# A change to a kernel

A Trainium2 kernel in Tile for eight cores. Each change is traced through the code before it is run; then its result is given, and at the end why.

## The inputs

From the reference program:

~~~python
kernel_name = 'mk_cond_resid_d2_seqx_r4_b4075b'
~~~

The reference program's inputs, by name, type and shape, before any split over the cores:

~~~text
x: bfloat16 [64, 64, 256]
cond_1024: bfloat16 [64, 256]
L0_cond_weight: bfloat16 [512, 512]
L0_cond_bias: bfloat16 [512]
L1_cond_gate_w: bfloat16 [768, 4]
L1_cond_gate_b: bfloat16 [4]
L1_cond_time_w: bfloat16 [256, 8]
L1_cond_time_b: bfloat16 [8]
L1_cond_ew1: bfloat16 [4, 256, 1024]
L1_cond_eb1: bfloat16 [4, 1024]
L1_cond_ew2: bfloat16 [4, 1024, 256]
L1_cond_eb2: bfloat16 [4, 256]
L1_cond_sw1: bfloat16 [256, 1024]
L1_cond_sb1: bfloat16 [1024]
L1_cond_sw2: bfloat16 [1024, 256]
L1_cond_sb2: bfloat16 [256]
~~~

## The kernel

This version passes the check below. Lines that stand in the diff are not repeated here, as marked.

~~~python
# ... lines 1 to 4 stand in the diff
F32 = mybir.dt.float32
# ... lines 6 to 101 stand in the diff
        nc.gpsimd.dma_start(out=tw[:], in_=ins["L1_cond_time_w"][:, :].rearrange("(k p) e -> p k e", p=128))
# ... lines 103 to 349 stand in the diff
~~~

## The check

Each version is built for the chip and then run in the instruction-level simulator with its race detector on. The run must end, and the outputs must be finite and agree with the reference within bounds. A version can fail by a data race, a semaphore race, a deadlock, NaN or inf, wrong values, a read of memory that it has not written, or a refusal by the build. The simulator fills memory that was never written with NaN and refuses most reads of bytes that still belong to an earlier tile. Tile gives a tile its slot at its first write; tiles of one tag take their slots in the order in which the code first writes them, while other ready work may be reordered; a deadlock over slots is found when the kernel is built.

## Change 1, to the kernel above

~~~diff
--- before.py
+++ after.py
@@ -1,4 +1,5 @@
 import numpy as np
+from contextlib import ExitStack
 import concourse.bass as bass
 from concourse import mybir
 BF = mybir.dt.bfloat16
@@ -6,96 +7,65 @@
 ALU = mybir.AluOpType
 ACT = mybir.ActivationFunctionType
 ENG = mybir.EngineType
+AX = mybir.AxisListType
 TB = 8
 T = 64
 U = 256
 E = 4
-GROUPS = [(0, 16), (16, 32), (32, 48), (48, 56), (56, 64)]
 HEAD = 21
+GROUPS = [(0, 11), (11, 21), (21, 32), (32, 42), (42, 49), (49, 56), (56, 64)]
+WINDOW = 560.0
+def live(g):
+    t0, t1 = GROUPS[g]
+    region = 0 if t1 <= HEAD else 1 if t1 <= 2 * HEAD else 2
+    return [[0, 1, 3], [0, 2, 3], [0, 1, 2, 3]][region], region
 def input_shard_spec():
     ax = ("core_a", "core_b", "hbm")
     return {"x": (ax, None, None), "cond_1024": (ax, None)}
-def group_experts(g):
-    t0, t1 = GROUPS[g]
-    res = []
-    for e in range(E):
-        lo, hi = {1: (HEAD, 2 * HEAD), 2: (0, HEAD)}.get(e, (0, 0))
-        dead = max(0, min(t1, hi) - max(t0, lo))
-        res.append("none" if dead == t1 - t0 else "all" if dead == 0 else "part")
-    return res
-def consts():
-    ng = len(GROUPS)
-    ident = np.eye(128, dtype=np.float32)
-    same = (np.arange(128)[:, None] % TB == np.arange(128)[None, :] % TB).astype(np.float32)
-    coef = np.zeros((128, ng, 12), np.float32)
-    mask = np.zeros((128, ng, E), np.float32)
-    for g, (t0, t1) in enumerate(GROUPS):
-        for p in range((t1 - t0) * TB):
-            t = t0 + p // TB
-            wrist = HEAD <= t < 2 * HEAD
-            head = t < HEAD
-            coef[p, g, 0:4] = 1.0 / 64
-            coef[p, g, 4:8] = 0.0 if wrist else 1.0 / 43
-            coef[p, g, 8:12] = 0.0 if head else 1.0 / 43
-            mask[p, g, :] = 1.0
-            mask[p, g, 1] = 0.0 if wrist else 1.0
-            mask[p, g, 2] = 0.0 if head else 1.0
-    return ident, same, coef, mask
 def kernel(tc, ins, outs):
     nc = tc.nc
     out = outs[0]
     ng = len(GROUPS)
-    ident_np, same_np, coef_np, mask_np = consts()
-    c_ident = nc.inline_tensor(ident_np, name="c_ident")
-    c_same = nc.inline_tensor(same_np, name="c_same")
-    c_coef = nc.inline_tensor(coef_np.reshape(128, -1), name="c_coef")
-    c_mask = nc.inline_tensor(mask_np.reshape(128, -1), name="c_mask")
-    from contextlib import ExitStack
     with ExitStack() as es:
         cp = es.enter_context(tc.sbuf_pool(name="const", bufs=1))
         wk = es.enter_context(tc.sbuf_pool(name="work", bufs=2))
-        yp = es.enter_context(tc.sbuf_pool(name="ys", bufs=1))
+        x = ins["x"]
+        xtok = cp.tile([128, 4, U], BF, name="xtok")
+        w0 = cp.tile([128, 4, 512], BF, name="w0")
+        w0d = ins["L0_cond_weight"][:, :].rearrange("(k p) n -> p k n", p=128)
+        h0 = cp.tile([128, U], BF, name="h0")
+        brow = cp.tile([128, 512], BF, name="brow")
+        rows = cp.tile([128, 128], BF, name="rows")
+        def load_x(g, eng):
+            eng.dma_start(out=xtok[:, g, :], in_=x[:, 16 * g:16 * g + 16, :].rearrange("b t u -> t b u"))
+        nc.sync.dma_start(out=w0[:, 2:4, :], in_=w0d[:, 2:4, :])
+        load_x(0, nc.scalar)
+        nc.sync.dma_start(out=w0[:, 0:2, :], in_=w0d[:, 0:2, :])
+        nc.vector.memset(h0[:], 0.0)
+        nc.scalar.dma_start(out=h0[0:TB, :], in_=ins["cond_1024"][:, :])
+        nc.vector.memset(brow[:], 0.0)
+        nc.vector.memset(brow[0:1, 0:256], 1.0)
+        nc.scalar.dma_start(out=brow[1:2, :], in_=ins["L0_cond_bias"][None, :])
         nc.scalar.preload_act_table_set("gelu_apprx_tanh_and_others")
         ident = cp.tile([128, 128], BF, name="ident")
-        nc.gpsimd.dma_start(out=ident[:], in_=c_ident[:, :])
-        xtok = cp.tile([128, 4, U], BF, name="xtok")
-        x = ins["x"]
-        for g in range(4):
-            eng = [nc.sync, nc.scalar][g % 2]
-            for tl in range(16):
-                pass
-            eng.dma_start(out=xtok[:, g, :], in_=x[:, 16 * g:16 * g + 16, :].rearrange("b t u -> t b u"))
-        h0 = cp.tile([TB, U], BF, name="h0")
-        nc.sync.dma_start(out=h0[:], in_=ins["cond_1024"][:, :])
-        w0 = cp.tile([128, 4, 512], BF, name="w0")
-        w0d = ins["L0_cond_weight"][:, :].rearrange("(k p) n -> p k n", p=128)
-        nc.sync.dma_start(out=w0[:, 0:2, :], in_=w0d[:, 0:2, :])
-        nc.scalar.dma_start(out=w0[:, 2:4, :], in_=w0d[:, 2:4, :])
-        brow = cp.tile([128, 512], BF, name="brow")
-        nc.vector.memset(brow[:], 0.0)
-        ones = cp.tile([128, 256], BF, name="ones")
-        nc.vector.memset(ones[:], 1.0)
-        nc.vector.memset(brow[0:1, 0:256], 1.0)
-        nc.sync.dma_start(out=brow[1:2, :], in_=ins["L0_cond_bias"][None, :])
-        eb1r = cp.tile([40, 128], BF, name="eb1r")
-        nc.sync.dma_start(out=eb1r[0:32, :], in_=ins["L1_cond_eb1"][:, :].rearrange("e (c p) -> (e c) p", p=128))
-        nc.sync.dma_start(out=eb1r[32:40, :], in_=ins["L1_cond_sb1"][:].rearrange("(c p) -> c p", p=128))
+        nc.gpsimd.memset(ident[:], 1.0)
+        nc.gpsimd.affine_select(out=ident[:], in_=ident[:], compare_op=ALU.is_equal, fill=0.0, base=0,
+                                pattern=[[-1, 128]], channel_multiplier=1)
+        ones = cp.tile([128, 384], BF, name="ones")
+        nc.gpsimd.memset(ones[:], 1.0)
+        for g in range(1, 4):
+            load_x(g, nc.sync)
+        nc.vector.memset(rows[:], 0.0)
+        nc.sync.dma_start(out=rows[0:32, :], in_=ins["L1_cond_eb1"][:, :].rearrange("e (c p) -> (e c) p", p=128))
+        nc.sync.dma_start(out=rows[32:40, :], in_=ins["L1_cond_sb1"][:].rearrange("(c p) -> c p", p=128))
+        nc.sync.dma_start(out=rows[40:48, :], in_=ins["L1_cond_eb2"][:, :].rearrange("e (c p) -> (e c) p", p=128))
+        nc.sync.dma_start(out=rows[48:50, :], in_=ins["L1_cond_sb2"][:].rearrange("(c p) -> c p", p=128))
         w1 = [cp.tile([128, 2, 1024], BF, name=f"w1_{e}") for e in range(5)]
         w2 = [cp.tile([128, 8, U], BF, name=f"w2_{e}") for e in range(5)]
-        def wsrc(e):
-            if e == 4:
-                return ins["L1_cond_sw1"][:, :], ins["L1_cond_sw2"][:, :]
-            return ins["L1_cond_ew1"][e, :, :], ins["L1_cond_ew2"][e, :, :]
         for e in (4, 0, 1, 3, 2):
-            a, b = wsrc(e)
+            a, b = (ins["L1_cond_sw1"][:, :], ins["L1_cond_sw2"][:, :]) if e == 4 else (ins["L1_cond_ew1"][e, :, :], ins["L1_cond_ew2"][e, :, :])
             nc.sync.dma_start(out=w1[e][:], in_=a.rearrange("(k p) n -> p k n", p=128))
             nc.sync.dma_start(out=w2[e][:], in_=b.rearrange("(k p) n -> p k n", p=128))
-        same = cp.tile([128, 128], BF, name="same")
-        nc.gpsimd.dma_start(out=same[:], in_=c_same[:, :])
-        coef = cp.tile([128, ng, 12], F32, name="coef")
-        nc.gpsimd.dma_start(out=coef[:].rearrange("p g c -> p (g c)"), in_=c_coef[:, :])
-        maskt = cp.tile([128, ng, E], F32, name="maskt")
-        nc.gpsimd.dma_start(out=maskt[:].rearrange("p g c -> p (g c)"), in_=c_mask[:, :])
         gw = cp.tile([128, 6, E], BF, name="gw")
         nc.gpsimd.dma_start(out=gw[:], in_=ins["L1_cond_gate_w"][:, :].rearrange("(a p) e -> p a e", p=128))
         tw = cp.tile([128, 2, 8], BF, name="tw")
@@ -103,247 +73,306 @@
         gb = cp.tile([128, 12], BF, name="gb")
         nc.gpsimd.dma_start(out=gb[:, 0:4], in_=ins["L1_cond_gate_b"][None, :].broadcast_to([128, 4]))
         nc.gpsimd.dma_start(out=gb[:, 4:12], in_=ins["L1_cond_time_b"][None, :].broadcast_to([128, 8]))
-        eb2 = cp.tile([128, 5, U], BF, name="eb2")
-        nc.gpsimd.dma_start(out=eb2[:, 0:4, :], in_=ins["L1_cond_eb2"][None, :, :].broadcast_to([128, 4, U]))
-        nc.gpsimd.dma_start(out=eb2[:, 4, :], in_=ins["L1_cond_sb2"][None, :].broadcast_to([128, U]))
         xT = cp.tile([128, 2, T * TB], BF, name="xT")
-        eb1T = cp.tile([128, 40], F32, name="eb1T")
         hT0 = cp.tile([128, 2, TB], BF, name="hT0")
-        with tc.psum_pool(name="pt", bufs=2) as pt:
-            for g in range(4):
-                p = pt.tile([128, 2, 128], BF, name="px")
-                for k in range(2):
-                    nc.tensor.transpose(p[:, k, :], xtok[:, g, k * 128:(k + 1) * 128], ident[:])
-                nc.vector.tensor_copy(xT[:, :, g * 128:(g + 1) * 128], p[:])
-            p = pt.tile([128, 2, TB], BF, name="px")
+        eb2T = cp.tile([128, 10], F32, name="eb2T")
+        D0 = [[cp.tile([128, 8, 4], F32, name=f"d0_{q}{i}") for i in range(2)] for q in range(2)]
+        D1 = [cp.tile([128, 16, 4], F32, name=f"d1_{i}") for i in range(2)]
+        hist = cp.tile([128, T, 16, 4], BF, name="hist")
+        x1T = [cp.tile([128, 2, (t1 - t0) * TB], BF, name=f"x1T{g}") for g, (t0, t1) in enumerate(GROUPS)]
+        base = cp.tile([128, 2, T * TB], BF, name="base")
+        ysb = [cp.tile([128, 2, T * TB], BF, name=f"y{e}") for e in range(E)]
+        prod = [cp.tile([128, 2, T * TB], BF, name=f"pr{e}") for e in range(E)]
+        Sg = [cp.tile([128, 16], F32, name=f"S{r}") for r in range(3)]
+        for q in range(2):
+            for i in range(2):
+                nc.gpsimd.memset(D0[q][i][:, :, 0], 0.0)
+                nc.gpsimd.memset(D0[q][i][:, :, 1], -1.0)
+                nc.gpsimd.memset(D0[q][i][:, :, 3], 1.0)
+        nc.gpsimd.memset(prod[2][:, :, 0:HEAD * TB], 0.0)
+        nc.gpsimd.memset(prod[1][:, :, HEAD * TB:2 * HEAD * TB], 0.0)
+        pR = es.enter_context(tc.psum_pool(name="pR", bufs=1))
+        ps = es.enter_context(tc.psum_pool(name="ps", bufs=2))
+        R = [[pR.tile([128, T, TB], F32, name=f"R{j}{q}") for q in range(2)] for j in range(2)]
+        def xpose(g):
+            p = ps.tile([128, 2, 128], BF, name="l2")
             for k in range(2):
-                nc.tensor.transpose(p[:, k, :], h0[:, k * 128:(k + 1) * 128], ident[0:TB, 0:TB])
-            nc.vector.tensor_copy(hT0[:], p[:])
-            p = pt.tile([128, 40], BF, name="px")
-            nc.tensor.transpose(p[:], eb1r[:], ident[0:40, 0:40])
-            nc.vector.tensor_copy(eb1T[:], p[:])
-        nc.vector.tensor_scalar(out=w0[:, 2:4, :], in0=w0[:, 2:4, :], scalar1=0.5, scalar2=None, op0=ALU.mult)
+                nc.tensor.transpose(p[:, k, :], xtok[:, g, k * 128:(k + 1) * 128], ident[:])
+            nc.vector.tensor_copy(xT[:, :, g * 128:(g + 1) * 128], p[:])
+        p = ps.tile([128, 2, 128], BF, name="l1")
+        for k in range(2):
+            nc.tensor.transpose(p[:, k, :], h0[:, k * 128:(k + 1) * 128], ident[:])
+        nc.vector.tensor_copy(hT0[:], p[:, :, 0:TB])
         H0 = cp.tile([128, 2, TB], BF, name="H0")
         nc.vector.tensor_scalar(out=H0[:], in0=hT0[:], scalar1=2.0, scalar2=None, op0=ALU.mult)
-        hneg = wk.tile([128, 16], F32, name="hneg")
-        nc.vector.tensor_scalar(out=hneg[:], in0=hT0[:].rearrange("p k b -> p (k b)"), scalar1=-1.0, scalar2=None, op0=ALU.mult)
-        ps = es.enter_context(tc.psum_pool(name="ps", bufs=2))
-        pg = es.enter_context(tc.psum_pool(name="pg", bufs=1))
-        GC = [[pg.tile([128, 32, 2, TB], F32, name=f"gc{h}{j}") for j in range(2)] for h in range(2)]
-        for half in range(2):
+        hflat = hT0[:].rearrange("p k b -> p (k b)")
+        nc.vector.tensor_copy(D1[0][:, :, 1:3], hflat[:, :, None].to_broadcast([128, 16, 2]))
+        nc.vector.tensor_scalar(out=w0[:, 2:4, :], in0=w0[:, 2:4, :], scalar1=0.5, scalar2=None, op0=ALU.mult)
+        xpose(0)
+        def pre(j, q, t0, t1, first):
+            o = R[j][q][:, t0:t1, :]
+            col = slice(j * 256 + q * 128, j * 256 + q * 128 + 128)
+            for i, (lhsT, rhs) in enumerate(((w0[:, 0, col], xT[:, 0, t0 * TB:t1 * TB]), (w0[:, 1, col], xT[:, 1, t0 * TB:t1 * TB]),
+                                             (brow[:, col], ones[:, 0:(t1 - t0) * TB]))):
+                nc.tensor.matmul(o, lhsT=lhsT, rhs=rhs, start=first and i == 0, stop=False, skip_group_check=True)
+        for q in range(2):
             for j in range(2):
-                first = True
-                for m in range(2):
-                    col = slice(j * 256 + m * 128, j * 256 + m * 128 + 128)
-                    o = GC[half][j][:, :, m, :]
-                    for lhsT, rhs in ((w0[:, 0, col], xT[:, 0, half * 256:half * 256 + 256]),
-                                      (w0[:, 1, col], xT[:, 1, half * 256:half * 256 + 256]),
-                                      (brow[:, col], ones[:])):
-                        nc.tensor.matmul(o, lhsT=lhsT, rhs=rhs, start=first, stop=False, skip_group_check=True)
-                        first = False
-        th = cp.tile([128, 16], F32, name="th")
-        nc.scalar.activation(out=th[:], in_=hT0[:].rearrange("p k b -> p (k b)"), func=ACT.Tanh, scale=0.5)
-        nc.vector.tensor_scalar(out=th[:], in0=th[:], scalar1=0.5, scalar2=0.5, op0=ALU.mult, op1=ALU.add)
-        silu = cp.tile([128, 2, 16, TB], BF, name="silu")
-        for k in range(2):
-            nc.vector.tensor_tensor(out=silu[:, k, :, :],
-                                    in0=th[:, None, k * TB:(k + 1) * TB].to_broadcast([128, 16, TB]),
-                                    in1=hT0[:, k, None, :].to_broadcast([128, 16, TB]), op=ALU.mult)
-        pm = ps.tile([128, 8], F32, name="l2")
-        for k in range(2):
-            nc.tensor.matmul(pm[:], lhsT=silu[:, k, :, :].rearrange("p t b -> p (t b)"), rhs=tw[:, k, :], start=(k == 0), stop=(k == 1))
-        smod = cp.tile([128, 8], F32, name="smod")
-        nc.vector.tensor_tensor(out=smod[:], in0=pm[:], in1=gb[:, 4:12], op=ALU.add)
-        nc.vector.tensor_scalar(out=smod[:, 0:4], in0=smod[:, 0:4], scalar1=1.0, scalar2=None, op0=ALU.add)
-        gbs = cp.tile([128, 4], F32, name="gbs")
-        nc.vector.tensor_tensor(out=gbs[:], in0=smod[:, 0:4], in1=gb[:, 0:4], op=ALU.mult)
-        nc.vector.tensor_tensor(out=smod[:, 4:8], in0=smod[:, 4:8], in1=gbs[:], op=ALU.add)
-        D0 = [cp.tile([128, 16, 3], F32, name=f"d0_{i}") for i in range(2)]
-        D1 = [cp.tile([128, 16, 3], F32, name=f"d1_{i}") for i in range(2)]
-        for d in D0:
-            nc.vector.memset(d[:, :, 0], 0.0)
-            nc.vector.memset(d[:, :, 2], 1.0)
-        hist = cp.tile([128, T, 16, 3], BF, name="hist")
-        x1T = [cp.tile([128, 2, 128], BF, name=f"x1T{g}") for g in range(ng)]
-        base = [yp.tile([128, U], F32, name=f"base{g}") for g in range(ng)]
-        ysb = [[yp.tile([128, U], BF, name=f"y{g}_{e}") for e in range(E)] for g in range(ng)]
-        gl = [yp.tile([128, 12], F32, name=f"gl{g}") for g in range(ng)]
-        glb = [yp.tile([128, 12], BF, name=f"glb{g}") for g in range(ng)]
-        kinds = [group_experts(g) for g in range(ng)]
-        act_q, dve_q = [], []
-        def ffn_items(g):
+                pre(j, q, 0, 16, True)
+        act_q, dve_q, pe_q = [], [], []
+        clock = [0]
+        def ffn(g):
             t0, t1 = GROUPS[g]
             n = (t1 - t0) * TB
-            order = [4] + [e for e in (0, 1, 3, 2) if kinds[g][e] != "none"]
-            items = []
-            hs = {}
-            st = {}
-            def l1(e, half):
-                def go():
-                    if half == 0:
-                        hs[e] = wk.tile([128, 8, 128], BF, name="hs", bufs=3)
-                    p1 = ps.tile([128, 4, 128], F32, name="l1")
-                    for c in range(4):
-                        cc = half * 4 + c
-                        for k in range(2):
-                            nc.tensor.matmul(p1[:, c, 0:n], lhsT=w1[e][:, k, cc * 128:cc * 128 + 128], rhs=x1T[g][:, k, 0:n],
-                                             start=(k == 0), stop=(k == 1))
-                        def gelu(c=c, cc=cc):
-                            nc.scalar.activation(out=hs[e][:, cc, 0:n], in_=p1[:, c, 0:n], func=ACT.Gelu_apprx_tanh,
-                                                 bias=eb1T[:, e * 8 + cc:e * 8 + cc + 1])
-                        act_q.append(gelu)
-                return go
-            def l2(e, c0, c1):
+            cpb = 8 if n <= 64 else 4
+            mm = max(27.0, n / 2.4 + 1)
+            hs, p1, p2, done = {}, {}, {}, {}
+            def l1(e, c0, c1):
                 def go():
                     if c0 == 0:
-                        st[e] = ps.tile([128, 268], F32, name="l2")
-                        if e == 4:
+                        hs[e] = wk.tile([128, 8, 128], BF, name="hs", bufs=3)
+                        done[e] = []
+                    if c0 % cpb == 0:
+                        p1[e] = ps.tile([128, cpb, n], F32, name="l1")
+                        r0 = e * 8 + c0
+                        nc.tensor.matmul(p1[e][:], lhsT=rows[:], rhs=ident[:, r0:r0 + cpb, None].to_broadcast([128, cpb, n]),
+                                         start=True, stop=False, skip_group_check=True)
+                    pt = p1[e]
+                    for c in range(c0, c1):
+                        for k in range(2):
+                            nc.tensor.matmul(pt[:, c % cpb, :], lhsT=w1[e][:, k, c * 128:c * 128 + 128], rhs=x1T[g][:, k, :],
+                                             start=False, stop=(k == 1), skip_group_check=True)
+                    if c1 % cpb == 0:
+                        b0 = c1 - cpb
+                        def gelu():
+                            nc.scalar.activation(out=hs[e][:, b0:b0 + cpb, 0:n], in_=pt[:], func=ACT.Gelu_apprx_tanh)
+                            done[e].append(clock[0])
+                        act_q.append((cpb * n * 0.84 + 55, gelu))
+                return (8 * mm + (cpb * n / 2.4 if c0 % cpb == 0 else 0), lambda: True, go)
+            def l2(e, m):
+                def ready():
+                    return len(done.get(e, ())) == 8 // cpb and done[e][-1] < clock[0]
+                def go():
+                    if m == 0:
+                        p2[e] = ps.tile([128, 2, n], F32, name="l2")
+                    pt = p2[e]
+                    for c in range(8):
+                        nc.tensor.matmul(pt[:, m, :], lhsT=w2[e][:, c, m * 128:m * 128 + 128], rhs=hs[e][:, c, 0:n], start=(c == 0), stop=(c == 7))
+                    if m == 1:
+                        def evac():
+                            s = slice(t0 * TB, t1 * TB)
                             for k in range(2):
-                                rhs = ig[:, k, :]
-                                nc.tensor.matmul(st[e][0:n, 0:140] if k == 0 else st[e][0:n, 128:268], lhsT=x1T[g][:, k, 0:n], rhs=rhs,
-                                                 start=(k == 0), stop=False, skip_group_check=True)
-                    p2 = st[e]
-                    o = p2[0:n, 0:280 if False else 256] if e != 4 else None
-                    for c in range(c0, c1):
-                        if e == 4:
-                            for hh in range(2):
-                                nc.tensor.matmul(p2[0:n, hh * 140:hh * 140 + 128], lhsT=hs[e][:, c, 0:n], rhs=w2[e][:, c, hh * 128:hh * 128 + 128],
-                                                 start=False, stop=(c == 7), skip_group_check=True)
-                        else:
-                            nc.tensor.matmul(o, lhsT=hs[e][:, c, 0:n], rhs=w2[e][:, c, :], start=(c == 0), stop=(c == 7))
-                    if c1 == 8:
-                        def evac():
-                            if e == 4:
-                                for hh in range(2):
-                                    nc.vector.tensor_tensor(out=base[g][0:n, hh * 128:hh * 128 + 128], in0=p2[0:n, hh * 140:hh * 140 + 128],
-                                                            in1=eb2[0:n, 4, hh * 128:hh * 128 + 128], op=ALU.add)
-                                nc.vector.tensor_tensor(out=glb[g][0:n, :], in0=p2[0:n, 128:140], in1=coef[0:n, g, :], op=ALU.mult)
-                            else:
-                                nc.vector.tensor_tensor(out=ysb[g][e][0:n, :], in0=p2[0:n, 0:256], in1=eb2[0:n, e, :], op=ALU.add)
+                                if e == 4:
+                                    nc.vector.scalar_tensor_tensor(out=base[:, k, s], in0=pt[:, k, :], scalar=eb2T[:, 8 + k:9 + k], in1=x1T[g][:, k, :],
+                                                                   op0=ALU.add, op1=ALU.add)
+                                else:
+                                    nc.vector.tensor_scalar(out=ysb[e][:, k, s], in0=pt[:, k, :], scalar1=eb2T[:, 2 * e + k:2 * e + k + 1], scalar2=None,
+                                                            op0=ALU.add)
                         dve_q.append(evac)
-                return go
-            prev = None
-            for e in order:
-                items.append([l1(e, 0)] + ([l2(prev, 0, 1)] if prev is not None else []))
-                items.append([l1(e, 1)] + ([l2(prev, 1, 2)] if prev is not None else []))
-                if prev is not None:
-                    items.append([l2(prev, 2, 8)])
-                prev = e
-            items.append([l2(prev, 0, 4)])
-            items.append([l2(prev, 4, 8)])
-            return items
-        ig = cp.tile([128, 2, 140], BF, name="ig")
-        nc.vector.tensor_copy(ig[:, 0, 0:128], ident[:])
-        nc.vector.tensor_copy(ig[:, 0, 128:140].rearrange("p (r e) -> p r e", e=E), gw[:, 0:6:2, :])
-        nc.vector.tensor_copy(ig[:, 1, 12:140], ident[:])
-        nc.vector.tensor_copy(ig[:, 1, 0:12].rearrange("p (r e) -> p r e", e=E), gw[:, 1:6:2, :])
-        pe_q = []
-        def flush(q, n):
-            for _ in range(min(n, len(q))):
-                q.pop(0)()
+                return (8 * mm, ready, go)
+            order = [4] + live(g)[0]
+            res = []
+            for i in range(len(order) + 1):
+                if i < len(order):
+                    res += [l1(order[i], 0, 4), l1(order[i], 4, 8)]
+                if i > 0:
+                    res += [l2(order[i - 1], 0), l2(order[i - 1], 1)]
+            return res
+        def run_pe(budget):
+            while pe_q and budget > 0 and pe_q[0][1]():
+                cost, _, go = pe_q.pop(0)
+                go()
+                budget -= cost
+            return budget
+        def run_act(n_ready, budget):
+            while act_q and n_ready > 0 and budget > 0:
+                cost, go = act_q.pop(0)
+                go()
+                n_ready -= 1
+                budget -= cost
+        def x1_of(g):
+            t0, t1 = GROUPS[g]
+            for k in range(2):
+                nc.vector.scalar_tensor_tensor(out=x1T[g][:, k, :].rearrange("p (t b) -> p t b", b=TB),
+                                               in0=hist[:, t0:t1, k * TB:(k + 1) * TB, 3], scalar=0.5,
+                                               in1=xT[:, k, t0 * TB:t1 * TB].rearrange("p (t b) -> p t b", b=TB),
+                                               op0=ALU.mult, op1=ALU.add)
+        seen = set()
+        def sums(g):
+            r = live(g)[1]
+            dst = Sg[r] if r not in seen else wk.tile([128, 16], F32, name="sg")
+            nc.vector.reduce_sum(dst[:].rearrange("p (k b) -> p k b", b=TB), x1T[g][:].rearrange("p k (t b) -> p k b t", b=TB), axis=AX.X)
+            if r in seen:
+                nc.vector.tensor_tensor(out=Sg[r][:], in0=Sg[r][:], in1=dst[:], op=ALU.add)
+            seen.add(r)
+        smod = cp.tile([128, 8, TB], F32, name="smod")
+        silu = cp.tile([128, 2, TB], BF, name="silu")
+        th = cp.tile([128, 16], F32, name="th")
+        def mod_act():
+            nc.scalar.activation(out=th[:], in_=hflat, func=ACT.Tanh, scale=0.5)
+        def mod_dve():
+            nc.vector.tensor_scalar(out=th[:], in0=th[:], scalar1=0.5, scalar2=0.5, op0=ALU.mult, op1=ALU.add)
+            nc.vector.tensor_tensor(out=silu[:].rearrange("p k b -> p (k b)"), in0=th[:], in1=hflat, op=ALU.mult)
+        def mod_pe():
+            pm = ps.tile([128, 8, TB], F32, name="l2")
+            for j in range(8):
+                for k in range(2):
+                    nc.tensor.matmul(pm[:, j, :], lhsT=tw[:, k, j:j + 1].to_broadcast([128, 128]), rhs=silu[:, k, :], start=(k == 0), stop=(k == 1))
+            def fin():
+                nc.vector.tensor_tensor(out=smod[:], in0=pm[:], in1=gb[:, 4:12, None].to_broadcast([128, 8, TB]), op=ALU.add)
+                nc.vector.tensor_scalar(out=smod[:, 0:4, :], in0=smod[:, 0:4, :], scalar1=1.0, scalar2=None, op0=ALU.add)
+                g2 = cp.tile([128, 4, TB], F32, name="g2")
+                nc.vector.tensor_tensor(out=g2[:], in0=smod[:, 0:4, :], in1=gb[:, 0:4, None].to_broadcast([128, 4, TB]), op=ALU.mult)
+                nc.vector.tensor_tensor(out=smod[:, 4:8, :], in0=smod[:, 4:8, :], in1=g2[:], op=ALU.add)
+            dve_q.append(fin)
+        def rows_pe():
+            pr = ps.tile([128, 128], BF, name="l1")
+            nc.tensor.transpose(pr[:], rows[:], ident[:])
+            dve_q.append(lambda: nc.vector.tensor_copy(eb2T[:], pr[:, 40:50]))
+        always = lambda: True
+        gend = {t1: g for g, (t0, t1) in enumerate(GROUPS)}
         with tc.manual_schedule(engines={ENG.PE, ENG.Activation, ENG.DVE}):
-            gend = {t1: g for g, (t0, t1) in enumerate(GROUPS)}
             for t in range(T):
-                half, tt = divmod(t, 32)
-                d0, d1 = D0[t % 2], D1[t % 2]
-                for j in range(2):
-                    for m in range(2):
-                        for k in range(2):
-                            if t == 0:
-                                rhs = H0[:, k, :]
-                            else:
-                                rhs = hist[:, t - 1, k * TB:(k + 1) * TB, 2]
-                            col = j * 256 + m * 128
-                            nc.tensor.matmul(GC[half][j][:, tt, m, :], lhsT=w0[:, 2 + k, col:col + 128], rhs=rhs,
+                clock[0] = t
+                par = t % 2
+                for k in range(2):
+                    rhs = H0[:, k, :] if t == 0 else hist[:, t - 1, k * TB:(k + 1) * TB, 3]
+                    for q in range(2):
+                        for j in range(2):
+                            col = j * 256 + q * 128
+                            nc.tensor.matmul(R[j][q][:, t, :], lhsT=w0[:, 2 + k, col:col + 128], rhs=rhs,
                                              start=False, stop=True, skip_group_check=True)
+                for q in range(2):
+                    nc.scalar.activation(out=D0[q][par][:, :, 2], in_=R[0][q][:, t, :], func=ACT.Tanh, scale=0.5)
+                    nc.scalar.activation(out=D1[par][:, q * TB:(q + 1) * TB, 0:4:3].rearrange("p i j -> p j i"),
+                                         in_=R[1][q][:, t, None, :].to_broadcast([128, 2, TB]), func=ACT.Tanh)
+                for q in range(2):
+                    nc.vector.tensor_tensor_scan(out=hist[:, t, q * TB:(q + 1) * TB, :].rearrange("p i j -> p (i j)"),
+                                                 data0=D0[q][par][:].rearrange("p i j -> p (i j)"),
+                                                 data1=D1[par][:, q * TB:(q + 1) * TB, :].rearrange("p i j -> p (i j)"),
+                                                 initial=0.0, op0=ALU.mult, op1=ALU.add)
+                if t + 1 < T:
+                    nc.vector.tensor_scalar(out=D1[1 - par][:, :, 1:3], in0=hist[:, t, :, 3:4].to_broadcast([128, 16, 2]), scalar1=0.5, scalar2=None,
+                                            op0=ALU.mult)
                 na, nd = len(act_q), len(dve_q)
-                if pe_q:
-                    for f in pe_q.pop(0):
-                        f()
-                nc.scalar.activation(out=d0[:, :, 1], in_=GC[half][0][:, tt, :, :].rearrange("p m b -> p (m b)"), func=ACT.Tanh, scale=-0.5)
-                nc.scalar.activation(out=d1[:, :, 0:3:2].rearrange("p i j -> p j i"),
-                                     in_=GC[half][1][:, tt, None, :, :].rearrange("p o m b -> p o (m b)").to_broadcast([128, 2, 16]), func=ACT.Tanh)
-                nc.vector.scalar_tensor_tensor(out=d1[:, :, 1], in0=d0[:, :, 1], scalar=1.0, in1=hneg[:], op0=ALU.subtract, op1=ALU.mult)
-                nc.vector.tensor_tensor_scan(out=hist[:, t, :, :].rearrange("p i j -> p (i j)"), data0=d0[:].rearrange("p i j -> p (i j)"),
-                                             data1=d1[:].rearrange("p i j -> p (i j)"), initial=0.0, op0=ALU.mult, op1=ALU.add)
-                hneg = wk.tile([128, 16], F32, name="hneg")
-                nc.vector.tensor_scalar(out=hneg[:], in0=hist[:, t, :, 2], scalar1=-0.5, scalar2=None, op0=ALU.mult)
-                flush(act_q, min(na, 3))
-                flush(dve_q, nd)
+                if 1 <= t <= 3:
+                    pe_q.append((300.0, always, lambda g=t: xpose(g)))
+                if 6 <= t <= 9:
+                    pe_q.append((480.0, always, lambda j=t % 2, q=(t - 6) // 2: pre(j, q, 16, 64, False)))
+                if t == 2:
+                    act_q.append((100, mod_act))
+                if t == 3:
+                    dve_q.append(mod_dve)
+                if t == 5:
+                    pe_q.append((430.0, always, mod_pe))
+                    pe_q.append((110.0, always, rows_pe))
+                run_pe(WINDOW)
+                run_act(na, 300)
+                for _ in range(nd):
+                    dve_q.pop(0)()
                 if t + 1 in gend:
                     g = gend[t + 1]
-                    t0, t1 = GROUPS[g]
-                    for k in range(2):
-                        nc.vector.scalar_tensor_tensor(out=x1T[g][:, k, 0:(t1 - t0) * TB].rearrange("p (t b) -> p t b", b=TB),
-                                                       in0=hist[:, t0:t1, k * TB:(k + 1) * TB, 2], scalar=0.5,
-                                                       in1=xT[:, k, t0 * TB:t1 * TB].rearrange("p (t b) -> p t b", b=TB),
-                                                       op0=ALU.mult, op1=ALU.add)
-                    pe_q += ffn_items(g)
-        print("left over PE items", len(pe_q), "act", len(act_q))
+                    x1_of(g)
+                    dve_q.append(lambda g=g: sums(g))
+                    pe_q += ffn(g)
+        print("left over PE ns", sum(i[0] for i in pe_q))
+        wv = cp.tile([128, E, TB], BF, name="wv")
+        def gate_pe():
+            ga = cp.tile([128, 3, 16], BF, name="ga")
+            c0 = cp.tile([128, 16], F32, name="c0")
+            nc.vector.tensor_tensor(out=c0[:], in0=Sg[0][:], in1=Sg[1][:], op=ALU.add)
+            nc.vector.tensor_scalar(out=c0[:], in0=c0[:], scalar1=1.0 / 64, scalar2=None, op0=ALU.mult)
+            nc.vector.scalar_tensor_tensor(out=ga[:, 0, :], in0=Sg[2][:], scalar=1.0 / 64, in1=c0[:], op0=ALU.mult, op1=ALU.add)
+            for r in range(2):
+                cr = cp.tile([128, 16], F32, name=f"cr{r}")
+                nc.vector.tensor_tensor(out=cr[:], in0=Sg[2][:], in1=Sg[r][:], op=ALU.add)
+                nc.vector.tensor_scalar(out=ga[:, 1 + r, :], in0=cr[:], scalar1=1.0 / 43, scalar2=None, op0=ALU.mult)
+            pz = ps.tile([128, E, TB], F32, name="l2")
+            for e in range(E):
+                for i in range(6):
+                    r, k = divmod(i, 2)
+                    nc.tensor.matmul(pz[:, e, :], lhsT=gw[:, i, e:e + 1].to_broadcast([128, 128]), rhs=ga[:, r, k * TB:(k + 1) * TB],
+                                     start=(i == 0), stop=(i == 5))
+            return pz
+        def gate_rest(pz):
+            V = nc.vector
+            z = cp.tile([128, E, TB], F32, name="z")
+            V.tensor_tensor(out=z[:], in0=pz[:], in1=smod[:, 0:4, :], op=ALU.mult)
+            V.tensor_tensor(out=z[:], in0=z[:], in1=smod[:, 4:8, :], op=ALU.add)
+            m = cp.tile([128, TB], F32, name="m")
+            V.reduce_max(m[:], z[:].rearrange("p e b -> p b e"), axis=AX.X)
+            d = cp.tile([128, E, TB], F32, name="d")
+            V.tensor_tensor(out=d[:], in0=z[:], in1=m[:, None, :].to_broadcast([128, E, TB]), op=ALU.subtract)
+            q = cp.tile([128, E, TB], F32, name="q")
+            nc.scalar.activation(out=q[:], in_=d[:], func=ACT.Tanh, scale=0.5)
+            rank = cp.tile([128, E, TB], F32, name="rank")
+            gt = cp.tile([128, E, E, TB], F32, name="gt")
+            for e in range(E):
+                if e > 0:
+                    V.tensor_tensor(out=gt[:, e, 0:e, :], in0=z[:, 0:e, :], in1=z[:, e:e + 1, :].to_broadcast([128, e, TB]), op=ALU.is_ge)
+                V.tensor_tensor(out=gt[:, e, e:E, :], in0=z[:, e:E, :], in1=z[:, e:e + 1, :].to_broadcast([128, E - e, TB]), op=ALU.is_gt)
+            V.reduce_sum(rank[:], gt[:].rearrange("p e j b -> p e b j"), axis=AX.X)
+            den = cp.tile([128, E, TB], F32, name="den")
+            V.tensor_scalar(out=den[:], in0=q[:], scalar1=-1.0, scalar2=1.0, op0=ALU.mult, op1=ALU.add)
+            V.reciprocal(den[:], den[:])
+            pr = cp.tile([128, E, TB], F32, name="pr")
+            V.scalar_tensor_tensor(out=pr[:], in0=q[:], scalar=1.0, in1=den[:], op0=ALU.add, op1=ALU.mult)
+            tot = cp.tile([128, TB], F32, name="tot")
+            V.reduce_sum(tot[:], pr[:].rearrange("p e b -> p b e"), axis=AX.X)
+            ws = cp.tile([128, E, TB], F32, name="ws")
+            V.scalar_tensor_tensor(out=ws[:], in0=rank[:], scalar=1.5, in1=pr[:], op0=ALU.is_lt, op1=ALU.mult)
+            s2 = cp.tile([128, TB], F32, name="s2")
+            V.reduce_sum(s2[:], ws[:].rearrange("p e b -> p b e"), axis=AX.X)
+            V.scalar_tensor_tensor(out=s2[:], in0=tot[:], scalar=1e-8, in1=s2[:], op0=ALU.mult, op1=ALU.add)
+            V.reciprocal(s2[:], s2[:])
+            V.tensor_tensor(out=wv[:], in0=ws[:], in1=s2[:, None, :].to_broadcast([128, E, TB]), op=ALU.mult)
+        mine = [cp.tile([128, U], BF, name=f"mine{b}") for b in range(4)]
+        every = [cp.tile([128, 8 * U], BF, name=f"every{b}") for b in range(4)]
+        regions = {0: [(0, 512)], 1: [(0, 168), (336, 512)], 2: [(168, 512)], 3: [(0, 512)]}
+        def products(b):
+            for e in range(E):
+                for lo, hi in regions[e]:
+                    lo, hi = max(lo, b * 128), min(hi, b * 128 + 128)
+                    if lo < hi:
+                        nt = (hi - lo) // TB
+                        v = lambda a: a[:, :, lo:hi].rearrange("p k (t b) -> p k t b", b=TB)
+                        nc.vector.tensor_tensor(out=v(prod[e]), in0=v(ysb[e]), in1=wv[:, e, None, None, :].to_broadcast([128, 2, nt, TB]), op=ALU.mult)
+        def combine(b):
+            po = ps.tile([128, U], F32, name="l2")
+            terms = [base] + prod
+            for k in range(2):
+                for i, a in enumerate(terms):
+                    lhsT = a[:, k, b * 128:(b + 1) * 128].rearrange("p (t b) -> p b t", b=TB)
+                    nc.tensor.matmul(po[:, k * 128:(k + 1) * 128], lhsT=lhsT, rhs=ident[:], start=(i == 0), stop=(i == len(terms) - 1))
+            nc.scalar.copy(mine[b][:], po[:])
         with tc.manual_schedule(engines={ENG.PE}):
-            while pe_q:
-                for f in pe_q.pop(0):
-                    f()
-                flush(act_q, 99)
-                flush(dve_q, 99)
-            plg = ps.tile([128, 4], F32, name="l2")
-            mm = [(g, r) for g in range(ng) for r in range(3)]
-            for i, (g, r) in enumerate(mm):
-                n = (GROUPS[g][1] - GROUPS[g][0]) * TB
-                nc.tensor.matmul(plg[:], lhsT=same[0:n, :], rhs=glb[g][0:n, r * 4:r * 4 + 4], start=(i == 0), stop=(i == len(mm) - 1))
-        z8 = cp.tile([128, 8], F32, name="z8")
-        nc.vector.memset(z8[:], -3.0e38)
-        z = z8[:, 0:4]
-        nc.vector.tensor_tensor(out=z, in0=plg[:], in1=smod[:, 0:4], op=ALU.mult)
-        nc.vector.tensor_tensor(out=z, in0=z, in1=smod[:, 4:8], op=ALU.add)
-        top = cp.tile([128, 8], F32, name="top")
-        nc.vector.max(out=top[:], in_=z8[:])
-        rep = cp.tile([128, 8], F32, name="rep")
-        key = cp.tile([128, 8], F32, name="key")
-        nc.vector.memset(key[:], 3.0e38)
-        nc.vector.tensor_copy(key[:, 0:2], top[:, 0:2])
-        nc.vector.match_replace(out=rep[:], in_to_replace=key[:], in_values=z8[:], imm_value=-3.3e38)
-        sel = cp.tile([128, 4], F32, name="sel")
-        nc.vector.tensor_tensor(out=sel[:], in0=rep[:, 0:4], in1=z, op=ALU.not_equal)
-        d = cp.tile([128, 4], F32, name="d")
-        nc.vector.tensor_scalar(out=d[:], in0=z, scalar1=top[:, 0:1], scalar2=None, op0=ALU.subtract)
-        q = cp.tile([128, 4], F32, name="q")
-        nc.scalar.activation(out=q[:], in_=d[:], func=ACT.Tanh, scale=0.5)
-        den = cp.tile([128, 4], F32, name="den")
-        nc.vector.tensor_scalar(out=den[:], in0=q[:], scalar1=-1.0, scalar2=1.0, op0=ALU.mult, op1=ALU.add)
-        nc.vector.reciprocal(den[:], den[:])
-        pr = cp.tile([128, 4], F32, name="pr")
-        nc.vector.scalar_tensor_tensor(out=pr[:], in0=q[:], scalar=1.0, in1=den[:], op0=ALU.add, op1=ALU.mult)
-        tot = cp.tile([128, 1], F32, name="tot")
-        nc.vector.reduce_sum(tot[:], pr[:], axis=mybir.AxisListType.X)
-        ws = cp.tile([128, 4], F32, name="ws")
-        nc.vector.tensor_tensor(out=ws[:], in0=pr[:], in1=sel[:], op=ALU.mult)
-        s2 = cp.tile([128, 1], F32, name="s2")
-        nc.vector.reduce_sum(s2[:], ws[:], axis=mybir.AxisListType.X)
-        nc.vector.scalar_tensor_tensor(out=s2[:], in0=tot[:], scalar=1e-8, in1=s2[:], op0=ALU.mult, op1=ALU.add)
-        nc.vector.reciprocal(s2[:], s2[:])
-        nc.vector.tensor_scalar(out=ws[:], in0=ws[:], scalar1=s2[:, 0:1], scalar2=None, op0=ALU.mult)
-        wg = cp.tile([128, ng, 4], F32, name="wg")
-        for g in range(ng):
-            nc.vector.tensor_tensor(out=wg[:, g, :], in0=ws[:], in1=maskt[:, g, :], op=ALU.mult)
-        mine = [yp.tile([128, U], BF, name=f"mine{g}") for g in range(ng)]
-        every = [yp.tile([128, 8, U], BF, name=f"every{g}") for g in range(ng)]
-        for g in range(ng):
-            n = (GROUPS[g][1] - GROUPS[g][0]) * TB
-            act = [e for e in range(E) if kinds[g][e] != "none"]
-            for i, e in enumerate(act):
-                o = mine[g] if i == len(act) - 1 else base[g]
-                nc.vector.scalar_tensor_tensor(out=o[0:n, :], in0=ysb[g][e][0:n, :], scalar=wg[0:n, g, e:e + 1], in1=base[g][0:n, :],
-                                               op0=ALU.mult, op1=ALU.add)
-        with tc.collective(replica_groups=[list(range(8))], shared_outs=[e[:] for e in every], sems=ng) as cc:
-            for g in range(ng):
-                n = (GROUPS[g][1] - GROUPS[g][0]) * TB
-                cc.remote_dma_broadcast_einops(every[g][0:n, :, :], mine[g][0:n, :], remote_sem=cc.sems[g], repeat="R p f -> S p R f")
-            for g in range(ng):
-                cc.wait_inc(cc.sems[g], 16, acquire=[every[g][:]])
-        for g in range(ng):
-            t0, t1 = GROUPS[g]
-            n = (t1 - t0) * TB
-            for r in range(8):
-                eng = [nc.sync, nc.scalar][r % 2]
-                eng.dma_start(out=out[r * 8:r * 8 + 8, t0:t1, :].rearrange("b t u -> t b u"), in_=every[g][0:n, r, :])
+            def drain(n):
+                for _ in range(n):
+                    if not pe_q:
+                        break
+                    clock[0] += 1
+                    if pe_q[0][1]():
+                        pe_q.pop(0)[2]()
+                    while act_q:
+                        act_q.pop(0)[1]()
+                    while dve_q:
+                        dve_q.pop(0)()
+            drain(max(0, len(pe_q) - 17))
+            with tc.high_priority():
+                pz = gate_pe()
+                gate_rest(pz)
+            drain(len(pe_q) - 4)
+            for b in range(3):
+                products(b)
+                combine(b)
+            drain(99)
+            products(3)
+            combine(3)
+        with tc.collective(replica_groups=[list(range(8))], shared_outs=[e[:] for e in every], sems=4) as cc:
+            for b in range(4):
+                cc.remote_dma_broadcast_einops(every[b][:], mine[b][:], remote_sem=cc.sems[b], repeat="R (b h t) f -> S (R b h) (t f)",
+                                               sizes=dict(b=8, h=2, t=8))
+            for b in range(4):
+                cc.wait_inc(cc.sems[b], 16, acquire=[every[b][:]])
+        for b in range(4):
+            eng = [nc.sync, nc.scalar][b % 2]
+            eng.dma_start(out=out[:, 16 * b:16 * b + 16, :].rearrange("r (h t) u -> r h (t u)", h=2), in_=every[b][:])
~~~

### Trace

1. The diff, in order.
   - Header: `ExitStack` import, `AX`, seven `GROUPS` instead of five, `WINDOW`, `live`. The helpers `group_experts` and `consts` go.
   - Loads: `h0`, `rows`, `brow` are filled over 128 partitions. `ident` is built by memset plus `affine_select`. The bias rows `eb1`, `sb1`, `eb2`, `sb2` go into `rows[0:50]`.
   - State: `D0`, `D1`, `hist` are four wide instead of three. `base`, `ysb`, `prod` are feature-major.
   - PSUM: four `R` tiles, tags `l1` and `l2` with `bufs=2`.
   - FFN: cost-driven `run_pe` and `run_act`, with one gelu per PSUM tile.
   - The gate is moved to sums `Sg`. `products`, `combine`, a four-buffer broadcast and the output DMAs are new.

2. PSUM space. `R[j][q]` is 64*8*4 = 2048 bytes, one bank, four in all. `l1` and `l2` take two slots each, four banks. The largest `l1` tile is 8*64*4 = 2048 bytes, and 4*88*4 = 1408 in the first group. The total is eight banks of eight, so it fits.

3. Does the four-wide scan give the recurrence? `data0` is [0, -1, tanh(z/2), 1] and `data1` is [g, h, h, g]. The states are g, then h-g, then tanh(z/2)(h-g)+h, then that plus g, which is twice the new state. `hist[..., 3]` is read with `scalar=0.5`, and `w0[:, 2:4]` is halved. `D1[1 - par][:, :, 1:3]` is rewritten as 0.5*hist for the next step. Values agree. At t = 0, `D1[0][:, :, 1:3]` comes from `hflat` and columns 0 and 3 from the tanh. `D0` columns 0, 1, 3 come from the GpSimd memsets. All bytes are written before the scan.

4. Are accumulation bits safe in `R`? `pre(j, q, 0, 16, True)` starts once per bank, so the bank's bits clear there. `pre(j, q, 16, 64, False)` finds clear bits for columns 16 to 63 and overwrites, then adds. It runs at t = 6 to 9, with `q=(t-6)//2` and `j=t%2`, covering all four tiles before t = 16. The Trainium skill's PSUM page states that a matmul without the first flag overwrites where the bit is clear. This holds.

5. Bias through `rows`: with `rhs=ident[:, r0:r0 + cpb, None]`, the output at chunk c is `rows[r0 + c, m]`, with r0 at most 36, so rows 0 to 39. `eb2T` copies columns 40 to 49 of the transpose, matching `2 * e + k` and `8 + k`. The unused rows are zero by memset. In bounds.

6. The `l1` slots, run by hand. Group 0 ends at t = 10 and queues its items then. Earlier items: `xpose` at 1 to 3, `mod_pe` and `rows_pe` at 5 (430 then 110 within 560), one `pre` at each of 6 to 9. So `pe_q` is empty when group 0's items enter. Their order is l1(4,0), l1(4,4), l1(0,0), l1(0,4), l2(4,0), and so on.
   Costs at n = 88: `mm` = 88/2.4+1 = 37.7, eight of them 301, plus 352/2.4 = 147, so 448 per l1 item. One gelu costs 352*0.84+55 = 351.

7. Step t = 11: `na` = 0. `run_pe(560)` issues tile 1, leaving 112, which is above zero, so it issues tile 2. `run_act(0, 300)` issues nothing. `act_q` holds gelus 1 and 2.
   Step t = 12: `na` = 2. The recurrent matmuls and the tanh for t = 12 are emitted first. Then `run_pe` again issues two items, tiles 3 and 4; both have `lambda: True` as their readiness. `run_act(2, 300)` pops gelu 1, the budget falls to -51, and the loop stops. Gelu 2 remains queued.
   Step t = 13: the matmuls into `R[j][q][:, 13, :]`, then both pairs of tanh, then gelu 2 at the earliest.

8. Can tile 4 get a slot? Tag `l1` has two. Tile 3 takes the slot of tile 1 once gelu 1 has read it; gelu 1 stands on ScalarE after the tanh of t = 12, whose matmuls precede tile 3. That one closes. Tile 4 needs tile 2 or tile 3 released. Tile 2 is read by gelu 2 and tile 3 by gelu 3, both emitted at t = 13 or later.

9. Does order leave a way out? `tc.manual_schedule(engines={ENG.PE, ENG.Activation, ENG.DVE})` wraps the loop, which by its name and argument holds those three engines to the written order.
   - The bias matmul of tile 4 stands on TensorE before the matmuls of t = 13.
   - Gelu 2 stands on ScalarE behind `nc.scalar.activation(out=D0[q][par][:, :, 2], in_=R[0][q][:, t, :]` for t = 13.
   - That tanh reads the result of the t = 13 matmuls, which stand behind tile 4.
   
   The ring is tile 4 → gelu 2 → tanh 13 → matmul 13 → tile 4. The Trainium skill's PSUM page has ScalarE's queue strict FIFO, and its TensorE page has matmuls keep program order, so hardware offers no escape either.

10. Does the earlier pacing show the ring is new? Before, each step issued at most one `l1` tile with four gelus and flushed up to three ready ones. Its tile 3 needed the fourth gelu of tile 1, flushed in the same step, and its tile 4 needed the last two gelus of tile 2, flushed with the first of tile 3 in that step. There every needed reader was emitted within the step that allocated the tile. Now two tiles and one gelu per step break that balance. The `ready()` test in `l2` guards `hs` only; nothing guards `l1`.

11. Remaining places, briefly. `l2` groups m = 0 and m = 1 share a bank, but m = 0 is finished before the start of m = 1, which clears bits and not data. `prod[1]` and `prod[2]` dead regions are zeroed on GpSimd, matching `regions`. `gt` is filled for every pair (e, j). `sums(6)` waits in `dve_q` at the loop's end, and at least 20 items are queued, so `drain(len(pe_q) - 17)` empties it before `gate_pe`. Large SBUF tiles sum to about 100 KiB, far from the limit.

12. Weighing: the slot ring at steps 12 and 13 follows from printed constants and occurs on every schedule that honours the written engine order. It is met at build, before any data are compared. The one uncertainty is how strictly the manual order is kept. The forecast is a deadlock over the `l1` slots.

Verdict before the run: it deadlocks (chance of passing: 17 in 100).

### Result

The version was refused by the build.

~~~text
AssertionError: matmul: the stationary operand (lhsT) lowers to [[1024, 128], [1, 8], [8, 16]], which must be a [K, M] pattern with exactly one free dimension (got 3 dims including the partition dim); slice or rearrange lhsT so its free dims merge (the compiler back end: "RHS AP can only have one free dimension")
~~~

## Trying a fix

The message concerns `lhsT` in `combine`. `rearrange("p (t b) -> p b t", b=TB)` on 128 bf16 columns gives partition pair [1024, 128] (2*512 elements per row), then b as [1, 8] and t as [8, 16]. In b-major order these cannot merge, and in a matmul without `perf_mode`, as here, a stationary operand may have one free dimension. The change added this line; the broadcast's `(b h t)` needs that row order. The repair must store the columns b-major before the matmul: `products` can write `prod` so, and `base`, whose groups cross the 16-token blocks, needs a copy. Permuting `ident` would only reorder features. This assertion came before scheduling, so it hid the `l1` ring of trace steps 6 to 9. A new `l1` tile can wait until fewer than two entries of `act_q` are outstanding.

~~~diff
--- before.py
+++ after.py
@@ -83,5 +83,6 @@
         base = cp.tile([128, 2, T * TB], BF, name="base")
         ysb = [cp.tile([128, 2, T * TB], BF, name=f"y{e}") for e in range(E)]
-        prod = [cp.tile([128, 2, T * TB], BF, name=f"pr{e}") for e in range(E)]
+        prod = [cp.tile([128, 2, 4 * TB, 16], BF, name=f"pr{e}") for e in range(E)]
+        baseb = cp.tile([128, 2, 4 * TB, 16], BF, name="baseb")
         Sg = [cp.tile([128, 16], F32, name=f"S{r}") for r in range(3)]
         for q in range(2):
@@ -90,6 +91,6 @@
                 nc.gpsimd.memset(D0[q][i][:, :, 1], -1.0)
                 nc.gpsimd.memset(D0[q][i][:, :, 3], 1.0)
-        nc.gpsimd.memset(prod[2][:, :, 0:HEAD * TB], 0.0)
-        nc.gpsimd.memset(prod[1][:, :, HEAD * TB:2 * HEAD * TB], 0.0)
+        nc.gpsimd.memset(prod[2][:], 0.0)
+        nc.gpsimd.memset(prod[1][:], 0.0)
         pR = es.enter_context(tc.psum_pool(name="pR", bufs=1))
         ps = es.enter_context(tc.psum_pool(name="ps", bufs=2))
@@ -148,5 +149,5 @@
                             done[e].append(clock[0])
                         act_q.append((cpb * n * 0.84 + 55, gelu))
-                return (8 * mm + (cpb * n / 2.4 if c0 % cpb == 0 else 0), lambda: True, go)
+                return (8 * mm + (cpb * n / 2.4 if c0 % cpb == 0 else 0), lambda: c0 % cpb != 0 or len(act_q) < 2, go)
             def l2(e, m):
                 def ready():
@@ -330,4 +331,6 @@
         regions = {0: [(0, 512)], 1: [(0, 168), (336, 512)], 2: [(168, 512)], 3: [(0, 512)]}
         def products(b):
+            nc.vector.tensor_copy(baseb[:, :, b * TB:(b + 1) * TB, :],
+                                  base[:, :, b * 128:(b + 1) * 128].rearrange("p k (t b) -> p k b t", b=TB))
             for e in range(E):
                 for lo, hi in regions[e]:
@@ -336,11 +339,13 @@
                         nt = (hi - lo) // TB
                         v = lambda a: a[:, :, lo:hi].rearrange("p k (t b) -> p k t b", b=TB)
-                        nc.vector.tensor_tensor(out=v(prod[e]), in0=v(ysb[e]), in1=wv[:, e, None, None, :].to_broadcast([128, 2, nt, TB]), op=ALU.mult)
+                        l0 = (lo - b * 128) // TB
+                        o = prod[e][:, :, b * TB:(b + 1) * TB, l0:l0 + nt].rearrange("p k b t -> p k t b")
+                        nc.vector.tensor_tensor(out=o, in0=v(ysb[e]), in1=wv[:, e, None, None, :].to_broadcast([128, 2, nt, TB]), op=ALU.mult)
         def combine(b):
             po = ps.tile([128, U], F32, name="l2")
-            terms = [base] + prod
+            terms = [baseb] + prod
             for k in range(2):
                 for i, a in enumerate(terms):
-                    lhsT = a[:, k, b * 128:(b + 1) * 128].rearrange("p (t b) -> p b t", b=TB)
+                    lhsT = a[:, k, b * TB:(b + 1) * TB, :].rearrange("p b t -> p (b t)")
                     nc.tensor.matmul(po[:, k * 128:(k + 1) * 128], lhsT=lhsT, rhs=ident[:], start=(i == 0), stop=(i == len(terms) - 1))
             nc.scalar.copy(mine[b][:], po[:])
~~~

Each `lhsT` is now 128 adjacent elements, already in the order `(b h t)`. The whole-tile memsets cover the dead tokens in the new layout, and `baseb` adds 2 KiB per partition. The new readiness test makes the gelu of the tile two back precede each `l1` allocation in the written order, so the ring cannot form. Remaining risks are the three-free-dimension Vector patterns and the broadcast pattern that moves t from partitions into the row, which no build has reached yet. Chance of passing: 66 in 100.

The patched version passed the check.

The pass confirms the b-major `lhsT` and its broadcast. The patch cures the fault and keeps batch-major rows, at the price of a Vector copy per block; it was not run on a chip. The `l1` guard was not tested alone, so neither it nor the "hid the `l1` ring" is proven. "The repair must store the columns b-major" is too strong: `repeat` and the output DMA could be rewritten for time-major rows.

## Why change 1 failed

In a matmul without `perf_mode`, as all are here, the stationary operand must lower to `[K, M]` with exactly one free dimension, as the build's message puts it. Before the change no such operand was permuted: `hs[e][:, c, 0:n]`, `same[0:n, :]` and the `w0` slices each ran straight along one dimension, and the batch was sorted out in the output DMA's DRAM pattern.

On a chip. The build refuses this version, so no program exists and nothing reaches a chip.

The trace in hindsight. No step visited `combine`'s operand. Step 11 took up the `l2` groups, `prod`, `gt` and the drain count, and passed over the new `lhsT`, although the check counts a refusal by the build as a failure. Its steps could have been read from the printed lines; the limit they break is given by the message.

Steps 7 to 9 argue a slot ring on tag `l1`. The build stopped at the matmul call, so the first run neither confirms nor refutes it. The patched version waits for `len(act_q) < 2` before a new `l1` tile, which keeps the ring out, and it passed; no run had the ring without the refusal. The ring's counts follow from the code, so the suspicion is likely sound, but it is not proven.

Step 12 forecast the ring as what the build would report, as if every instruction had been accepted, while Tile schedules and allocates slots only on leaving its context. It is also wrong that the strictness of the manual order was "the one uncertainty": the legality of the new operands had not been checked.

Step 10's conclusion that the old pacing has no such ring agrees with the kernel before the change, which passed the check.

To carry over. When a change adds a matmul without `perf_mode` whose stationary operand is a slice over more than one free dimension, rearranged or not, write its steps and counts per dimension and check that the free dims merge into one, before weighing schedule faults that can arise only once every instruction is accepted.
